# Finer-grained pipelining of a hand-synchronised LoRA FFN kernel: half-chunk weight loads and splits, reordered one-time preparation, and a per-bank output tail

A Trainium2 kernel in raw Bass, reviewed for correctness before it was run.

## The reference

~~~python
import numpy as np
import jax
import jax.numpy as jnp
def _softmax(x, axis=-1):
    return jax.nn.softmax(x, axis=axis)
def _gelu(x):
    return jax.nn.gelu(x, approximate=True)
def _silu(x):
    return jax.nn.silu(x)
def _sigmoid(x):
    return jax.nn.sigmoid(x)
def _layernorm(x, axis=-1, eps=1e-05):
    m = jnp.mean(x, axis=axis, keepdims=True)
    v = jnp.var(x, axis=axis, keepdims=True)
    return (x - m) / jnp.sqrt(v + eps)
def _scatter_add(tgt, idx, src, axis=0):
    return tgt.at[idx].add(src)
def _segment_sum(src, seg, n):
    return jax.ops.segment_sum(src, seg, n)
kernel_name = 'mk_adaln_ffn_d1_seqx_r4_6b18a5'
def setup_inputs(seed: int=0):
    np.random.seed(seed)
    _w = jnp.asarray
    def _rec_inputs():
        import jax
        import jax.numpy as jnp
        _rk = jax.random.key(seed)
        x = -0.000125 + 0.9999 * jax.random.normal(jax.random.fold_in(_rk, 1), (8, 256, 1024), jnp.float32)
        _lenS = 256 - jax.random.randint(jax.random.fold_in(_rk, 7), (8,), 0, max(1, 256 // 4) + 1, jnp.int32)
        _lenS2 = 256 - jax.random.randint(jax.random.fold_in(_rk, 8), (8,), 0, max(1, 256 // 4) + 1, jnp.int32)
        itok_B_3_7 = jax.random.randint(jax.random.fold_in(_rk, 11), (8,), 3, 8, jnp.int32)
        return (x, itok_B_3_7)
    x, itok_B_3_7 = _rec_inputs()
    def _L0_cond_setup():
        import jax, jax.numpy as jnp
        import numpy as np
        MAX_LORAS, OUT, IN = (8, 1024, 1024)
        B, S = (4, 512)
        key = jax.random.key(seed)
        k1, k2, k3 = jax.random.split(key, 3)
        x = jax.random.normal(k1, (B, S, IN), dtype=jnp.float32)
        weight = jax.random.normal(k2, (MAX_LORAS, OUT, IN), dtype=jnp.float32) * 0.02
        adapter_ids = jax.random.randint(k3, (B,), 0, MAX_LORAS, dtype=jnp.int32)
        return {'x': x, 'weight': weight, 'adapter_ids': adapter_ids}
    _L0_cond_all = _L0_cond_setup()
    _L0_cond_in = {k: v for k, v in _L0_cond_all.items() if k in ('weight',)}
    del _L0_cond_all
    def _L0_ffn_setup():
        import jax, jax.numpy as jnp
        import numpy as np
        NUM_EXPERTS = 4
        HIDDEN = 1024
        RANK = 8
        ALPHA = 8.0
        SCALE = ALPHA / RANK
        key = jax.random.key(seed)
        ks = jax.random.split(key, 6)
        B, T, H, E, R = (4, 1024, HIDDEN, NUM_EXPERTS, RANK)
        x = jax.random.normal(ks[0], (B, T, H), dtype=jnp.float32)
        W_up = jax.random.normal(ks[1], (H, H), dtype=jnp.float32) / np.sqrt(H)
        gate_w = jax.random.normal(ks[2], (E, H), dtype=jnp.float32) / np.sqrt(H)
        expert_bias = jnp.zeros((E,), dtype=jnp.float32)
        lora_A = jax.random.normal(ks[3], (E, R, H), dtype=jnp.float32) / np.sqrt(H)
        lora_B = jax.random.normal(ks[4], (E, H, R), dtype=jnp.float32) * 0.01
        return {'x': x, 'W_up': W_up, 'gate_w': gate_w, 'expert_bias': expert_bias, 'lora_A': lora_A, 'lora_B': lora_B}
    _L0_ffn_all = _L0_ffn_setup()
    _L0_ffn_in = {k: v for k, v in _L0_ffn_all.items() if k in ('W_up', 'gate_w', 'expert_bias', 'lora_A', 'lora_B')}
    del _L0_ffn_all
    return {'x': x, 'itok_B_3_7': itok_B_3_7, 'L0_cond_weight': _L0_cond_in['weight'], 'L0_ffn_W_up': _L0_ffn_in['W_up'], 'L0_ffn_gate_w': _L0_ffn_in['gate_w'], 'L0_ffn_expert_bias': _L0_ffn_in['expert_bias'], 'L0_ffn_lora_A': _L0_ffn_in['lora_A'], 'L0_ffn_lora_B': _L0_ffn_in['lora_B']}
def reference(x, itok_B_3_7, L0_cond_weight, L0_ffn_W_up, L0_ffn_gate_w, L0_ffn_expert_bias, L0_ffn_lora_A, L0_ffn_lora_B):
    import jax
    import jax.numpy as jnp
    def _L0_cond_ref(x, weight, adapter_ids):
        import jax, jax.numpy as jnp
        import numpy as np
        MAX_LORAS, OUT, IN = (8, 1024, 1024)
        B, S = (4, 512)
        w = weight[adapter_ids]
        return jnp.einsum('bsi,boi->bso', x, w)
    def _L0_ffn_ref(x, W_up, gate_w, expert_bias, lora_A, lora_B):
        import jax, jax.numpy as jnp
        import numpy as np
        NUM_EXPERTS = 4
        HIDDEN = 1024
        RANK = 8
        ALPHA = 8.0
        SCALE = ALPHA / RANK
        B, T, H = x.shape
        E = gate_w.shape[0]
        x_flat = x.reshape(-1, H)
        logits = x_flat @ gate_w.T + expert_bias
        top1 = jnp.argmax(logits, axis=-1)
        one_hot = jax.nn.one_hot(top1, E, dtype=x_flat.dtype)
        base_out = jnp.einsum('bth,oh->bto', x, W_up)
        z = jnp.einsum('nh,erh->ner', x_flat, lora_A)
        d = jnp.einsum('ner,ehr->neh', z, lora_B) * SCALE
        delta = jnp.einsum('neh,ne->nh', d, one_hot)
        return base_out + delta.reshape(B, T, H)
    x = x + _L0_ffn_ref(_L0_cond_ref(x, L0_cond_weight, itok_B_3_7), L0_ffn_W_up, L0_ffn_gate_w, L0_ffn_expert_bias, L0_ffn_lora_A, L0_ffn_lora_B)
    return x
_drawn_inputs = setup_inputs
def setup_inputs(seed=0):
    import zlib
    import numpy as np
    out = dict(_drawn_inputs(seed))
    spreads = {'L0_ffn_expert_bias': (0.0, 0.8)}
    factors = {'L0_ffn_gate_w': 4.311, 'L0_ffn_lora_A': 3.694, 'L0_ffn_lora_B': 3.695}
    for name, (base, spread) in spreads.items():
        noise = np.random.default_rng([zlib.crc32(name.encode()), seed]).standard_normal(out[name].shape)
        drawn = base * np.exp(spread * noise) if base else spread * noise
        out[name] = jnp.asarray(drawn.astype(out[name].dtype))
    for name, factor in factors.items():
        out[name] = (out[name] * factor).astype(out[name].dtype)
    return out
~~~

## The kernel before

This version passed the check below.

~~~python
from contextlib import ExitStack
import concourse.bass as bass
from concourse import mybir
P = 128
F32 = mybir.dt.float32
F32R = mybir.dt.float32r
I32 = mybir.dt.int32
ALU = mybir.AluOpType
AX_X = mybir.AxisListType.X
def build(nc, xT, x, ids, w, w_up, gl, lora_b, bias, out):
    B, S, H = x.shape
    A = w.shape[0]
    KC = H // P
    OC = H // P
    T = S // P
    E = bias.shape[1]
    ER = lora_b.shape[0]
    R = ER // E
    GL = ER + E
    NW = H + 2 * GL
    RING = 4
    XH = 2
    XK = KC // XH
    CUT = (NW // 3 + 1) // 2 * 2
    BANK_C = H - 2 * CUT
    STEPS = 8
    assert T == 2 and 4 * ER == P and BANK_C + 2 * GL <= 512 and B >= 3
    with ExitStack() as ctx:
        def sb(name, shape, dt=F32):
            return ctx.enter_context(nc.sbuf_tensor(name, shape, dt))
        def sem(name):
            return ctx.enter_context(nc.semaphore(name))
        w_raw = sb("w_raw", [P, RING, KC * P])
        w_hi = sb("w_hi", [P, RING, KC * P], F32R)
        w_lo = sb("w_lo", [P, RING, KC * P], F32R)
        x_raw = sb("x_raw", [P, KC, S])
        x_hilo = sb("x_hilo", [P, KC, 2 * S], F32R)
        up_raw = sb("up_raw", [P, RING, H])
        up_hi = sb("up_hi", [P, OC, NW], F32R)
        up_lo = sb("up_lo", [P, OC, H], F32R)
        gl_raw = sb("gl_raw", [P, OC, GL])
        y_small = sb("y_small", [P, 2, S])
        y_full = sb("y_full", [P, 2, S])
        y_hi = sb("y_hi", [P, OC, S], F32R)
        y_lo = sb("y_lo", [P, OC, S], F32R)
        rows = sb("rows", [P, T, H])
        lb_raw = sb("lb_raw", [P, H])
        lb_parts = sb("lb_parts", [P, H], F32R)
        bias_sb = sb("bias_sb", [P, E])
        rank = sb("rank", [P, E])
        eye_f = sb("eye_f", [P, P])
        eye = sb("eye", [P, P], F32R)
        zlo = sb("zlo", [P, T, GL])
        zg = sb("zg", [P, T, GL])
        lg = sb("lg", [P, T, E])
        lmax = sb("lmax", [P, T])
        score = sb("score", [P, T, E])
        smax = sb("smax", [P, T])
        zm = sb("zm", [P, T, ER])
        z_parts = sb("z_parts", [P, T, P], F32R)
        zT = sb("zT", [P, T, P], F32R)
        ps_y = [ctx.enter_context(nc.psum_tensor(f"ps_y{i}", [P, 512], F32)) for i in range(2)]
        ps_o = [ctx.enter_context(nc.psum_tensor(f"ps_o{t}", [P, 3, 512], F32)) for t in range(T)]
        x_raw_in = [sem(f"x_raw_in{h}") for h in range(XH)]
        w_raw_in = [sem(f"w_raw_in{s}") for s in range(RING)]
        up_raw_in = [sem(f"up_raw_in{s}") for s in range(RING)]
        rows_in = [sem(f"rows_in{t}") for t in range(T)]
        gl_in = sem("gl_in")
        lb_in = sem("lb_in")
        bias_in = sem("bias_in")
        x_hi_ready = sem("x_hi_ready")
        x_ready = sem("x_ready")
        w_hi_ready = sem("w_hi_ready")
        w_ready = sem("w_ready")
        up_hi_ready = sem("up_hi_ready")
        up_ready = sem("up_ready")
        gl_hi_ready = sem("gl_hi_ready")
        gl_ready = sem("gl_ready")
        lb_hi_ready = sem("lb_hi_ready")
        lb_ready = sem("lb_ready")
        eye_step = sem("eye_step")
        eye_ready = sem("eye_ready")
        rank_ready = sem("rank_ready")
        y_done = sem("y_done")
        y_small_ready = sem("y_small_ready")
        y_full_ready = sem("y_full_ready")
        y_hi_ready = sem("y_hi_ready")
        y_ready = sem("y_ready")
        z_done = sem("z_done")
        z_step = sem("z_step")
        z_parts_ready = sem("z_parts_ready")
        zt_done = sem("zt_done")
        zt_ready = sem("zt_ready")
        out_done = sem("out_done")
        out_ready = sem("out_ready")
        stored = [sem(f"stored{t}") for t in range(T)]
        block = ctx.enter_context(nc.Block())
        @block.sync
        def _(sp):
            def adapter(b):
                i = sp.value_load(ids[0:1, b:b + 1] if isinstance(b, int) else ids[0:1, bass.ds(b, 1)])
                i = i + (i < 0) * A
                i = i * (i > -1)
                i = i + (i > A - 1) * (A - 1 - i)
                return sp.snap(i, min_val=0, max_val=A - 1)
            def load_w(b, c, i):
                if not (isinstance(b, int) and b == 0 and c < RING):
                    sp.wait_ge(w_ready, b * OC + c - RING + 1)
                sp.dma_start(w_raw[:, c % RING, :], w[bass.ds(i * OC + c, 1), :, :].rearrange("a p n -> (a p) n")
                             ).then_inc(w_raw_in[c % RING], 16)
            def load_x(b, h):
                if not (isinstance(b, int) and b == 0):
                    sp.wait_ge(x_ready, (b - 1) * XH + h + 1)
                sp.dma_start(x_raw[:, h * XK:(h + 1) * XK, :], xT[b, :, h * XK:(h + 1) * XK, :]
                             ).then_inc(x_raw_in[h], 16)
            def load_up(c):
                if c >= RING:
                    sp.wait_ge(up_ready, c - RING + 1)
                sp.dma_start(up_raw[:, c % RING, :], w_up[c, :, :]).then_inc(up_raw_in[c % RING], 16)
            def load_rows(b, t):
                if not (isinstance(b, int) and b == 0):
                    sp.wait_ge(stored[t], b * 16)
                sp.dma_start(rows[:, t, :], x[b, t * P:(t + 1) * P, :]).then_inc(rows_in[t], 16)
            def store_rows(b, t):
                sp.wait_ge(out_ready, (b * T + t + 1) * 2)
                sp.dma_start(out[b, t * P:(t + 1) * P, :], rows[:, t, :]).then_inc(stored[t], 16)
            load_x(0, 0)
            i = adapter(0)
            load_w(0, 0, i)
            load_x(0, 1)
            for c in range(1, RING):
                load_w(0, c, i)
            sp.dma_start(gl_raw[:, :, :], gl[:, :, :]).then_inc(gl_in, 16)
            for c in range(RING):
                load_up(c)
                load_w(0, RING + c, i)
            for k in range(4):
                sp.dma_start(lb_raw[k * ER:(k + 1) * ER, :], lora_b[:, :]).then_inc(lb_in, 16)
            sp.dma_start(bias_sb[:, :], bias[:, :]).then_inc(bias_in, 16)
            for h in range(XH):
                load_x(1, h)
            i = adapter(1)
            for c in range(RING):
                load_up(RING + c)
            for c in range(RING):
                load_w(1, c, i)
            for t in range(T):
                load_rows(0, t)
            with sp.Fori(0, B - 2) as b:
                i = adapter(b + 1)
                for c in range(RING, OC):
                    load_w(b + 1, c, i)
                for h in range(XH):
                    load_x(b + 2, h)
                for t in range(T):
                    store_rows(b, t)
                i = adapter(b + 2)
                for c in range(RING):
                    load_w(b + 2, c, i)
                for t in range(T):
                    load_rows(b + 1, t)
            i = adapter(B - 1)
            for c in range(RING, OC):
                load_w(B - 1, c, i)
            for t in range(T):
                store_rows(B - 2, t)
            for t in range(T):
                load_rows(B - 1, t)
            for t in range(T):
                store_rows(B - 1, t)
            for t in range(T):
                sp.wait_ge(stored[t], B * 16)
        @block.gpsimd
        def _(pool):
            pool.memset(eye_f[:, :], 0.0).then_inc(eye_step, 1)
            pool.wait_ge(eye_step, 1)
            pool.affine_select(out=eye_f[:, :], in_=eye_f[:, :], compare_op=ALU.not_equal, fill=1.0,
                               base=0, pattern=[[-1, P]], channel_multiplier=1).then_inc(eye_step, 1)
            for e in range(E):
                pool.memset(rank[:, e:e + 1], float(E - e)).then_inc(rank_ready, 1)
        @block.scalar
        def _(act):
            def x_hi(b, h):
                if not (isinstance(b, int) and b == 0):
                    act.wait_ge(y_done, b * OC)
                act.wait_ge(x_raw_in[h], (b + 1) * 16)
                act.copy(x_hilo[:, h * XK:(h + 1) * XK, 0:S], x_raw[:, h * XK:(h + 1) * XK, :]
                         ).then_inc(x_hi_ready, 1)
            def w_hi_part(b, c):
                if not (isinstance(b, int) and b == 0 and c < RING):
                    act.wait_ge(y_done, b * OC + c - RING + 1)
                act.wait_ge(w_raw_in[c % RING], (b * (OC // RING) + c // RING + 1) * 16)
                act.copy(w_hi[:, c % RING, :], w_raw[:, c % RING, :]).then_inc(w_hi_ready, 1)
            def up_hi_part(c):
                act.wait_ge(up_raw_in[c % RING], (c // RING + 1) * 16)
                act.copy(up_hi[:, c, 0:H], up_raw[:, c % RING, :]).then_inc(up_hi_ready, 1)
            def constants():
                act.wait_ge(gl_in, 16)
                act.copy(up_hi[:, :, H:H + GL], gl_raw[:, :, :]).then_inc(gl_hi_ready, 1)
                act.wait_ge(lb_in, 4 * 16)
                act.copy(lb_parts[:, :], lb_raw[:, :]).then_inc(lb_hi_ready, 1)
                act.wait_ge(eye_step, 2)
                act.copy(eye[:, :], eye_f[:, :]).then_inc(eye_ready, 1)
            def batch(b, first=False, last=False):
                for c in range(OC):
                    act.wait_ge(y_done, b * OC + c + 1)
                    act.copy(y_small[:, c % 2, :], ps_y[c % 2][:, S:2 * S]).then_inc(y_small_ready, 1)
                    if c < OC - RING:
                        w_hi_part(b, RING + c)
                    if first:
                        if c == RING - 1:
                            constants()
                        up_hi_part(c)
                    act.wait_ge(y_full_ready, b * OC + c + 1)
                    act.copy(y_hi[:, c, :], y_full[:, c % 2, :]).then_inc(y_hi_ready, 1)
                if not last:
                    for h in range(XH):
                        x_hi(b + 1, h)
                    for c in range(RING):
                        w_hi_part(b + 1, c)
                for t in range(T):
                    act.wait_ge(zt_done, b * T + t + 1)
                    act.copy(zT[:, t, :], ps_y[t][:, 0:P]).then_inc(zt_ready, 1)
            x_hi(0, 0)
            w_hi_part(0, 0)
            x_hi(0, 1)
            for c in range(1, RING):
                w_hi_part(0, c)
            batch(0, first=True)
            with act.Fori(1, B - 1) as b:
                batch(b)
            batch(B - 1, last=True)
        @block.vector
        def _(dve):
            def x_lo(b, h):
                dve.wait_ge(x_hi_ready, b * XH + h + 1)
                part = x_hilo[:, h * XK:(h + 1) * XK, :]
                dve.tensor_tensor(part[:, :, S:2 * S], x_raw[:, h * XK:(h + 1) * XK, :],
                                  part[:, :, 0:S].bitcast(F32), ALU.subtract).then_inc(x_ready, 1)
            def w_lo_part(b, c):
                dve.wait_ge(w_hi_ready, b * OC + c + 1)
                dve.tensor_tensor(w_lo[:, c % RING, :], w_raw[:, c % RING, :],
                                  w_hi[:, c % RING, :].bitcast(F32), ALU.subtract).then_inc(w_ready, 1)
            def up_lo_part(c):
                dve.wait_ge(up_hi_ready, c + 1)
                dve.tensor_tensor(up_lo[:, c, :], up_raw[:, c % RING, :],
                                  up_hi[:, c, 0:H].bitcast(F32), ALU.subtract).then_inc(up_ready, 1)
            def constants():
                dve.wait_ge(gl_hi_ready, 1)
                dve.tensor_tensor(up_hi[:, :, H + GL:NW], gl_raw[:, :, :],
                                  up_hi[:, :, H:H + GL].bitcast(F32), ALU.subtract).then_inc(gl_ready, 1)
                dve.wait_ge(lb_hi_ready, 1)
                for k in (1, 3):
                    part = slice(k * ER, (k + 1) * ER)
                    dve.tensor_tensor(lb_parts[part, :], lb_raw[part, :], lb_parts[part, :].bitcast(F32),
                                      ALU.subtract).then_inc(lb_ready, 1)
            def choose(b, t):
                n = b * T + t
                def link(i, ins):
                    ins.then_inc(z_step, 1)
                    dve.wait_ge(z_step, n * STEPS + i)
                ps = ps_o[t][:, 2, :]
                dve.wait_ge(z_done, n + 1)
                link(1, dve.tensor_copy(zlo[:, t, :], ps[:, BANK_C + GL:BANK_C + 2 * GL]))
                link(2, dve.tensor_tensor(zg[:, t, :], ps[:, BANK_C:BANK_C + GL], zlo[:, t, :], ALU.add))
                link(3, dve.tensor_tensor(lg[:, t, :], zg[:, t, ER:], bias_sb[:, :], ALU.add))
                link(4, dve.reduce_max(lmax[:, t:t + 1], lg[:, t, :], AX_X))
                link(5, dve.scalar_tensor_tensor(score[:, t, :], lg[:, t, :], lmax[:, t:t + 1], rank[:, :],
                                                 ALU.is_ge, ALU.mult))
                link(6, dve.reduce_max(smax[:, t:t + 1], score[:, t, :], AX_X))
                link(7, dve.scalar_tensor_tensor(
                    zm[:, t, :].rearrange("p (e r) -> p e r", r=R),
                    score[:, t, :].unsqueeze(2).to_broadcast([P, E, R]), smax[:, t:t + 1],
                    zg[:, t, 0:ER].rearrange("p (e r) -> p e r", r=R), ALU.is_equal, ALU.mult))
                twice = zm[:, t, :].unsqueeze(1).to_broadcast([P, 2, ER])
                hi = z_parts[:, t, 0:2 * ER].rearrange("p (k n) -> p k n", k=2)
                lo = z_parts[:, t, 2 * ER:].rearrange("p (k n) -> p k n", k=2)
                link(8, dve.tensor_copy(hi, twice))
                dve.tensor_tensor(lo, twice, hi.bitcast(F32), ALU.subtract).then_inc(z_parts_ready, 1)
            def finish(b, t):
                dve.wait_ge(out_done, b * T + t + 1)
                dve.wait_ge(rows_in[t], (b + 1) * 16)
                ab = rows[:, t, 0:2 * CUT].rearrange("p (k n) -> p k n", k=2)
                dve.tensor_tensor(ab, ps_o[t][:, 0:2, 0:CUT], ab, ALU.add).then_inc(out_ready, 1)
                dve.tensor_tensor(rows[:, t, 2 * CUT:], ps_o[t][:, 2, 0:BANK_C], rows[:, t, 2 * CUT:],
                                  ALU.add).then_inc(out_ready, 1)
            def batch(b, first=False, last=False):
                for c in range(OC):
                    dve.wait_ge(y_small_ready, b * OC + c + 1)
                    if c >= 2 or not first:
                        dve.wait_ge(y_hi_ready, b * OC + c - 1)
                    dve.tensor_tensor(y_full[:, c % 2, :], ps_y[c % 2][:, 0:S], y_small[:, c % 2, :],
                                      ALU.add).then_inc(y_full_ready, 1)
                    if c < OC - RING:
                        w_lo_part(b, RING + c)
                    if first:
                        if c == RING - 1:
                            constants()
                        up_lo_part(c)
                    dve.wait_ge(y_hi_ready, b * OC + c + 1)
                    dve.tensor_tensor(y_lo[:, c, :], y_full[:, c % 2, :], y_hi[:, c, :].bitcast(F32),
                                      ALU.subtract).then_inc(y_ready, 1)
                if not last:
                    for h in range(XH):
                        x_lo(b + 1, h)
                    for c in range(RING):
                        w_lo_part(b + 1, c)
                for t in range(T):
                    choose(b, t)
                for t in range(T):
                    finish(b, t)
            x_lo(0, 0)
            w_lo_part(0, 0)
            x_lo(0, 1)
            for c in range(1, RING):
                w_lo_part(0, c)
            dve.wait_ge(bias_in, 16)
            dve.wait_ge(rank_ready, E)
            batch(0, first=True)
            with dve.Fori(1, B - 1) as b:
                batch(b)
            batch(B - 1, last=True)
        @block.tensor
        def _(pe):
            def first_product(b):
                for c in range(OC):
                    pe.wait_ge(w_ready, b * OC + c + 1)
                    if c >= 2:
                        pe.wait_ge(y_full_ready, b * OC + c - 1)
                    for k in range(KC):
                        if c == 0 and k % XK == 0:
                            pe.wait_ge(x_ready, b * XH + k // XK + 1)
                        cols = slice(k * P, (k + 1) * P)
                        pe.matmul(ps_y[c % 2][:, :], w_hi[:, c % RING, cols], x_hilo[:, k, :],
                                  start=(k == 0), stop=False)
                        last = pe.matmul(ps_y[c % 2][:, S:2 * S], w_lo[:, c % RING, cols], x_hilo[:, k, 0:S],
                                         start=False, stop=(k == KC - 1))
                    last.then_inc(y_done, 1)
            def bank_ab(t, c):
                toks = slice(t * P, (t + 1) * P)
                for y, up in ((y_hi, up_hi), (y_hi, up_lo), (y_lo, up_hi)):
                    for k in range(2):
                        pe.matmul(ps_o[t][:, k, 0:CUT], y[:, c, toks], up[:, c, k * CUT:(k + 1) * CUT],
                                  start=(c == 0 and y is y_hi and up is up_hi), stop=False)
            def bank_c(t, c):
                toks = slice(t * P, (t + 1) * P)
                terms = [(y_hi, up_hi, NW), (y_hi, up_lo, H), (y_lo, up_hi, H + GL)]
                for y, up, end in terms if c < OC - 1 else terms[::-1]:
                    last = pe.matmul(ps_o[t][:, 2, 0:end - 2 * CUT], y[:, c, toks], up[:, c, 2 * CUT:end],
                                     start=(c == 0 and end == NW), stop=(c == OC - 1 and end == NW))
                if c == OC - 1:
                    last.then_inc(z_done, 1)
            def transpose_z(b, t):
                pe.wait_ge(z_parts_ready, b * T + t + 1)
                pe.matmul(ps_y[t][:, 0:P], z_parts[:, t, :], eye[:, :], start=True, stop=True
                          ).then_inc(zt_done, 1)
            def add_lora(b, t):
                pe.wait_ge(zt_ready, b * T + t + 1)
                for k, n in enumerate((CUT, CUT, BANK_C)):
                    last = pe.matmul(ps_o[t][:, k, 0:n], zT[:, t, :], lb_parts[:, k * CUT:k * CUT + n],
                                     start=False, stop=True, skip_group_check=(k == 2))
                last.then_inc(out_done, 1)
            with pe.Fori(0, B) as b:
                first_product(b)
                pe.wait_ge(gl_ready, 1)
                for c in range(OC):
                    pe.wait_ge(up_ready, c + 1)
                    pe.wait_ge(y_ready, b * OC + c + 1)
                    bank_ab(0, c)
                    bank_c(0, c)
                for c in range(OC):
                    bank_c(1, c)
                pe.wait_ge(eye_ready, 1)
                transpose_z(b, 0)
                for c in range(OC):
                    if c == OC - 1:
                        transpose_z(b, 1)
                    bank_ab(1, c)
                pe.wait_ge(lb_ready, 2)
                for t in range(T):
                    add_lora(b, t)
def kernel(x, itok_B_3_7, L0_cond_weight, L0_ffn_W_up, L0_ffn_gate_w, L0_ffn_expert_bias, L0_ffn_lora_A,
           L0_ffn_lora_B):
    import numpy as np
    import concourse.bacc as bacc
    from concourse.bass_utils import run_bass_kernel_spmd
    x, ids, w, w_up, gate_w, bias, lora_a, lora_b = (np.asarray(a) for a in (
        x, itok_B_3_7, L0_cond_weight, L0_ffn_W_up, L0_ffn_gate_w, L0_ffn_expert_bias, L0_ffn_lora_A,
        L0_ffn_lora_B))
    B, S, H = x.shape
    A = w.shape[0]
    E, R, _ = lora_a.shape
    C = H // P
    arrays = {
        "xT": x.reshape(B, S, C, P).transpose(0, 3, 2, 1),
        "x": x,
        "ids": ids.reshape(1, B),
        "w": w.reshape(A, C, P, C, P).transpose(0, 1, 4, 3, 2).reshape(A * C, P, H),
        "w_up": w_up.T.reshape(C, P, H),
        "gl": np.concatenate([lora_a.reshape(E * R, H), gate_w]).T.reshape(C, P, E * R + E).transpose(1, 0, 2),
        "lora_b": lora_b.transpose(0, 2, 1).reshape(E * R, H),
        "bias": np.broadcast_to(bias, (P, E)),
    }
    arrays = {k: np.ascontiguousarray(a) for k, a in arrays.items()}
    nc = bacc.Bacc("TRN2", target_bir_lowering=False, num_devices=1)
    args = {k: nc.dram_tensor(f"{k}_dram", a.shape, mybir.dt.from_np(a.dtype), kind="ExternalInput").ap()
            for k, a in arrays.items()}
    out = nc.dram_tensor("out_dram", x.shape, F32, kind="ExternalOutput").ap()
    build(nc, *args.values(), out)
    r = run_bass_kernel_spmd(nc, [{f"{k}_dram": a for k, a in arrays.items()}], core_ids=[0])
    return r.results[0]["out_dram"]
~~~

## The change

The change shortens the start-up and the tail of each batch. Adapter weight chunks are split into hi and lo parts half a chunk at a time, and the first chunk is loaded as two DMAs so the tensor engine can start earlier. The one-time preparation of `up`, the gate and LoRA B moves to later chunks of the first batch. The LoRA product, the residual add and the store of the second token tile proceed bank by bank, with bank 0 of that tile computed last to overlap with the other banks' evacuation.

~~~diff
--- before.py
+++ after.py
@@ -18,10 +18,12 @@
     R = ER // E
     GL = ER + E
     NW = H + 2 * GL
     RING = 4
-    XH = 2
-    XK = KC // XH
+    HALVES = 2
+    HK = KC // HALVES
+    LAST = (2, 1, 0)
+    UP_AFTER = {4: (0,), 5: (1, 2), 6: (3, 4), 7: (5, 6, 7)}
     CUT = (NW // 3 + 1) // 2 * 2
     BANK_C = H - 2 * CUT
     STEPS = 8
     assert T == 2 and 4 * ER == P and BANK_C + 2 * GL <= 512 and B >= 3
@@ -60,9 +62,10 @@
         z_parts = sb("z_parts", [P, T, P], F32R)
         zT = sb("zT", [P, T, P], F32R)
         ps_y = [ctx.enter_context(nc.psum_tensor(f"ps_y{i}", [P, 512], F32)) for i in range(2)]
         ps_o = [ctx.enter_context(nc.psum_tensor(f"ps_o{t}", [P, 3, 512], F32)) for t in range(T)]
-        x_raw_in = [sem(f"x_raw_in{h}") for h in range(XH)]
+        x_raw_in = [sem(f"x_raw_in{h}") for h in range(HALVES)]
+        w_first_in = sem("w_first_in")
         w_raw_in = [sem(f"w_raw_in{s}") for s in range(RING)]
         up_raw_in = [sem(f"up_raw_in{s}") for s in range(RING)]
         rows_in = [sem(f"rows_in{t}") for t in range(T)]
         gl_in = sem("gl_in")
@@ -104,54 +107,65 @@
                 i = i + (i > A - 1) * (A - 1 - i)
                 return sp.snap(i, min_val=0, max_val=A - 1)
             def load_w(b, c, i):
                 if not (isinstance(b, int) and b == 0 and c < RING):
-                    sp.wait_ge(w_ready, b * OC + c - RING + 1)
+                    sp.wait_ge(w_ready, (b * OC + c - RING + 1) * HALVES)
                 sp.dma_start(w_raw[:, c % RING, :], w[bass.ds(i * OC + c, 1), :, :].rearrange("a p n -> (a p) n")
                              ).then_inc(w_raw_in[c % RING], 16)
+            def load_first_w(i, h):
+                part = slice(h * HK * P, (h + 1) * HK * P)
+                sp.dma_start(w_raw[:, 0, part], w[bass.ds(i * OC, 1), :, part].rearrange("a p n -> (a p) n")
+                             ).then_inc(w_first_in if h == 0 else w_raw_in[0], 16)
             def load_x(b, h):
                 if not (isinstance(b, int) and b == 0):
-                    sp.wait_ge(x_ready, (b - 1) * XH + h + 1)
-                sp.dma_start(x_raw[:, h * XK:(h + 1) * XK, :], xT[b, :, h * XK:(h + 1) * XK, :]
+                    sp.wait_ge(x_ready, (b - 1) * HALVES + h + 1)
+                sp.dma_start(x_raw[:, h * HK:(h + 1) * HK, :], xT[b, :, h * HK:(h + 1) * HK, :]
                              ).then_inc(x_raw_in[h], 16)
             def load_up(c):
                 if c >= RING:
                     sp.wait_ge(up_ready, c - RING + 1)
                 sp.dma_start(up_raw[:, c % RING, :], w_up[c, :, :]).then_inc(up_raw_in[c % RING], 16)
             def load_rows(b, t):
                 if not (isinstance(b, int) and b == 0):
-                    sp.wait_ge(stored[t], b * 16)
+                    sp.wait_ge(stored[t], b * 16 * (t + 1))
                 sp.dma_start(rows[:, t, :], x[b, t * P:(t + 1) * P, :]).then_inc(rows_in[t], 16)
             def store_rows(b, t):
-                sp.wait_ge(out_ready, (b * T + t + 1) * 2)
-                sp.dma_start(out[b, t * P:(t + 1) * P, :], rows[:, t, :]).then_inc(stored[t], 16)
+                toks = slice(t * P, (t + 1) * P)
+                if t == 0:
+                    sp.wait_ge(out_ready, b * 6 + 3)
+                    sp.dma_start(out[b, toks, :], rows[:, t, :]).then_inc(stored[t], 16)
+                else:
+                    sp.wait_ge(out_ready, b * 6 + 5)
+                    sp.dma_start(out[b, toks, CUT:], rows[:, t, CUT:]).then_inc(stored[t], 16)
+                    sp.wait_ge(out_ready, b * 6 + 6)
+                    sp.dma_start(out[b, toks, 0:CUT], rows[:, t, 0:CUT]).then_inc(stored[t], 16)
             load_x(0, 0)
             i = adapter(0)
-            load_w(0, 0, i)
+            for h in range(HALVES):
+                load_first_w(i, h)
             load_x(0, 1)
-            for c in range(1, RING):
+            for c in range(1, OC):
                 load_w(0, c, i)
             sp.dma_start(gl_raw[:, :, :], gl[:, :, :]).then_inc(gl_in, 16)
             for c in range(RING):
                 load_up(c)
-                load_w(0, RING + c, i)
             for k in range(4):
                 sp.dma_start(lb_raw[k * ER:(k + 1) * ER, :], lora_b[:, :]).then_inc(lb_in, 16)
             sp.dma_start(bias_sb[:, :], bias[:, :]).then_inc(bias_in, 16)
-            for h in range(XH):
+            for c in range(RING, OC):
+                load_up(c)
+            for h in range(HALVES):
                 load_x(1, h)
             i = adapter(1)
-            for c in range(RING):
-                load_up(RING + c)
             for c in range(RING):
                 load_w(1, c, i)
             for t in range(T):
                 load_rows(0, t)
             with sp.Fori(0, B - 2) as b:
                 i = adapter(b + 1)
                 for c in range(RING, OC):
                     load_w(b + 1, c, i)
-                for h in range(XH):
+                for h in range(HALVES):
                     load_x(b + 2, h)
                 for t in range(T):
                     store_rows(b, t)
                 i = adapter(b + 2)
@@ -168,9 +182,9 @@
                 load_rows(B - 1, t)
             for t in range(T):
                 store_rows(B - 1, t)
             for t in range(T):
-                sp.wait_ge(stored[t], B * 16)
+                sp.wait_ge(stored[t], B * 16 * (t + 1))
         @block.gpsimd
         def _(pool):
             pool.memset(eye_f[:, :], 0.0).then_inc(eye_step, 1)
             pool.wait_ge(eye_step, 1)
@@ -183,21 +197,27 @@
             def x_hi(b, h):
                 if not (isinstance(b, int) and b == 0):
                     act.wait_ge(y_done, b * OC)
                 act.wait_ge(x_raw_in[h], (b + 1) * 16)
-                act.copy(x_hilo[:, h * XK:(h + 1) * XK, 0:S], x_raw[:, h * XK:(h + 1) * XK, :]
+                act.copy(x_hilo[:, h * HK:(h + 1) * HK, 0:S], x_raw[:, h * HK:(h + 1) * HK, :]
                          ).then_inc(x_hi_ready, 1)
             def w_hi_part(b, c):
                 if not (isinstance(b, int) and b == 0 and c < RING):
                     act.wait_ge(y_done, b * OC + c - RING + 1)
-                act.wait_ge(w_raw_in[c % RING], (b * (OC // RING) + c // RING + 1) * 16)
-                act.copy(w_hi[:, c % RING, :], w_raw[:, c % RING, :]).then_inc(w_hi_ready, 1)
+                for h in range(HALVES):
+                    if isinstance(b, int) and (b, c, h) == (0, 0, 0):
+                        act.wait_ge(w_first_in, 16)
+                    else:
+                        act.wait_ge(w_raw_in[c % RING], (b * (OC // RING) + c // RING + 1) * 16)
+                    part = slice(h * HK * P, (h + 1) * HK * P)
+                    act.copy(w_hi[:, c % RING, part], w_raw[:, c % RING, part]).then_inc(w_hi_ready, 1)
             def up_hi_part(c):
                 act.wait_ge(up_raw_in[c % RING], (c // RING + 1) * 16)
                 act.copy(up_hi[:, c, 0:H], up_raw[:, c % RING, :]).then_inc(up_hi_ready, 1)
-            def constants():
+            def gate_hi():
                 act.wait_ge(gl_in, 16)
                 act.copy(up_hi[:, :, H:H + GL], gl_raw[:, :, :]).then_inc(gl_hi_ready, 1)
+            def lora_b_hi():
                 act.wait_ge(lb_in, 4 * 16)
                 act.copy(lb_parts[:, :], lb_raw[:, :]).then_inc(lb_hi_ready, 1)
                 act.wait_ge(eye_step, 2)
                 act.copy(eye[:, :], eye_f[:, :]).then_inc(eye_ready, 1)
@@ -206,16 +226,19 @@
                     act.wait_ge(y_done, b * OC + c + 1)
                     act.copy(y_small[:, c % 2, :], ps_y[c % 2][:, S:2 * S]).then_inc(y_small_ready, 1)
                     if c < OC - RING:
                         w_hi_part(b, RING + c)
-                    if first:
-                        if c == RING - 1:
-                            constants()
-                        up_hi_part(c)
                     act.wait_ge(y_full_ready, b * OC + c + 1)
                     act.copy(y_hi[:, c, :], y_full[:, c % 2, :]).then_inc(y_hi_ready, 1)
+                    if first:
+                        if c == min(UP_AFTER):
+                            gate_hi()
+                        for u in UP_AFTER.get(c, ()):
+                            up_hi_part(u)
+                if first:
+                    lora_b_hi()
                 if not last:
-                    for h in range(XH):
+                    for h in range(HALVES):
                         x_hi(b + 1, h)
                     for c in range(RING):
                         w_hi_part(b + 1, c)
                 for t in range(T):
@@ -232,24 +255,27 @@
             batch(B - 1, last=True)
         @block.vector
         def _(dve):
             def x_lo(b, h):
-                dve.wait_ge(x_hi_ready, b * XH + h + 1)
-                part = x_hilo[:, h * XK:(h + 1) * XK, :]
-                dve.tensor_tensor(part[:, :, S:2 * S], x_raw[:, h * XK:(h + 1) * XK, :],
+                dve.wait_ge(x_hi_ready, b * HALVES + h + 1)
+                part = x_hilo[:, h * HK:(h + 1) * HK, :]
+                dve.tensor_tensor(part[:, :, S:2 * S], x_raw[:, h * HK:(h + 1) * HK, :],
                                   part[:, :, 0:S].bitcast(F32), ALU.subtract).then_inc(x_ready, 1)
             def w_lo_part(b, c):
-                dve.wait_ge(w_hi_ready, b * OC + c + 1)
-                dve.tensor_tensor(w_lo[:, c % RING, :], w_raw[:, c % RING, :],
-                                  w_hi[:, c % RING, :].bitcast(F32), ALU.subtract).then_inc(w_ready, 1)
+                for h in range(HALVES):
+                    dve.wait_ge(w_hi_ready, (b * OC + c) * HALVES + h + 1)
+                    part = slice(h * HK * P, (h + 1) * HK * P)
+                    dve.tensor_tensor(w_lo[:, c % RING, part], w_raw[:, c % RING, part],
+                                      w_hi[:, c % RING, part].bitcast(F32), ALU.subtract).then_inc(w_ready, 1)
             def up_lo_part(c):
                 dve.wait_ge(up_hi_ready, c + 1)
                 dve.tensor_tensor(up_lo[:, c, :], up_raw[:, c % RING, :],
                                   up_hi[:, c, 0:H].bitcast(F32), ALU.subtract).then_inc(up_ready, 1)
-            def constants():
+            def gate_lo():
                 dve.wait_ge(gl_hi_ready, 1)
                 dve.tensor_tensor(up_hi[:, :, H + GL:NW], gl_raw[:, :, :],
                                   up_hi[:, :, H:H + GL].bitcast(F32), ALU.subtract).then_inc(gl_ready, 1)
+            def lora_b_lo():
                 dve.wait_ge(lb_hi_ready, 1)
                 for k in (1, 3):
                     part = slice(k * ER, (k + 1) * ER)
                     dve.tensor_tensor(lb_parts[part, :], lb_raw[part, :], lb_parts[part, :].bitcast(F32),
@@ -277,14 +303,14 @@
                 lo = z_parts[:, t, 2 * ER:].rearrange("p (k n) -> p k n", k=2)
                 link(8, dve.tensor_copy(hi, twice))
                 dve.tensor_tensor(lo, twice, hi.bitcast(F32), ALU.subtract).then_inc(z_parts_ready, 1)
             def finish(b, t):
-                dve.wait_ge(out_done, b * T + t + 1)
                 dve.wait_ge(rows_in[t], (b + 1) * 16)
-                ab = rows[:, t, 0:2 * CUT].rearrange("p (k n) -> p k n", k=2)
-                dve.tensor_tensor(ab, ps_o[t][:, 0:2, 0:CUT], ab, ALU.add).then_inc(out_ready, 1)
-                dve.tensor_tensor(rows[:, t, 2 * CUT:], ps_o[t][:, 2, 0:BANK_C], rows[:, t, 2 * CUT:],
-                                  ALU.add).then_inc(out_ready, 1)
+                for i, k in enumerate(range(3) if t == 0 else LAST):
+                    dve.wait_ge(out_done, (b * T + t) * 3 + i + 1)
+                    part = slice(k * CUT, min((k + 1) * CUT, H))
+                    dve.tensor_tensor(rows[:, t, part], ps_o[t][:, k, 0:part.stop - part.start],
+                                      rows[:, t, part], ALU.add).then_inc(out_ready, 1)
             def batch(b, first=False, last=False):
                 for c in range(OC):
                     dve.wait_ge(y_small_ready, b * OC + c + 1)
                     if c >= 2 or not first:
@@ -292,20 +318,26 @@
                     dve.tensor_tensor(y_full[:, c % 2, :], ps_y[c % 2][:, 0:S], y_small[:, c % 2, :],
                                       ALU.add).then_inc(y_full_ready, 1)
                     if c < OC - RING:
                         w_lo_part(b, RING + c)
-                    if first:
-                        if c == RING - 1:
-                            constants()
-                        up_lo_part(c)
                     dve.wait_ge(y_hi_ready, b * OC + c + 1)
                     dve.tensor_tensor(y_lo[:, c, :], y_full[:, c % 2, :], y_hi[:, c, :].bitcast(F32),
                                       ALU.subtract).then_inc(y_ready, 1)
+                    if first:
+                        if c == min(UP_AFTER):
+                            gate_lo()
+                        for u in UP_AFTER.get(c, ()):
+                            up_lo_part(u)
+                if first:
+                    lora_b_lo()
                 if not last:
-                    for h in range(XH):
+                    for h in range(HALVES):
                         x_lo(b + 1, h)
                     for c in range(RING):
                         w_lo_part(b + 1, c)
+                if first:
+                    dve.wait_ge(bias_in, 16)
+                    dve.wait_ge(rank_ready, E)
                 for t in range(T):
                     choose(b, t)
                 for t in range(T):
                     finish(b, t)
@@ -313,36 +345,35 @@
             w_lo_part(0, 0)
             x_lo(0, 1)
             for c in range(1, RING):
                 w_lo_part(0, c)
-            dve.wait_ge(bias_in, 16)
-            dve.wait_ge(rank_ready, E)
             batch(0, first=True)
             with dve.Fori(1, B - 1) as b:
                 batch(b)
             batch(B - 1, last=True)
         @block.tensor
         def _(pe):
             def first_product(b):
                 for c in range(OC):
-                    pe.wait_ge(w_ready, b * OC + c + 1)
                     if c >= 2:
                         pe.wait_ge(y_full_ready, b * OC + c - 1)
                     for k in range(KC):
-                        if c == 0 and k % XK == 0:
-                            pe.wait_ge(x_ready, b * XH + k // XK + 1)
+                        if k % HK == 0:
+                            pe.wait_ge(w_ready, (b * OC + c) * HALVES + k // HK + 1)
+                            if c == 0:
+                                pe.wait_ge(x_ready, b * HALVES + k // HK + 1)
                         cols = slice(k * P, (k + 1) * P)
                         pe.matmul(ps_y[c % 2][:, :], w_hi[:, c % RING, cols], x_hilo[:, k, :],
                                   start=(k == 0), stop=False)
                         last = pe.matmul(ps_y[c % 2][:, S:2 * S], w_lo[:, c % RING, cols], x_hilo[:, k, 0:S],
                                          start=False, stop=(k == KC - 1))
                     last.then_inc(y_done, 1)
-            def bank_ab(t, c):
+            def bank_ab(t, c, banks=(0, 1)):
                 toks = slice(t * P, (t + 1) * P)
-                for y, up in ((y_hi, up_hi), (y_hi, up_lo), (y_lo, up_hi)):
-                    for k in range(2):
+                for n, (y, up) in enumerate(((y_hi, up_hi), (y_hi, up_lo), (y_lo, up_hi))):
+                    for k in banks:
                         pe.matmul(ps_o[t][:, k, 0:CUT], y[:, c, toks], up[:, c, k * CUT:(k + 1) * CUT],
-                                  start=(c == 0 and y is y_hi and up is up_hi), stop=False)
+                                  start=(c == 0 and n == 0), stop=False)
             def bank_c(t, c):
                 toks = slice(t * P, (t + 1) * P)
                 terms = [(y_hi, up_hi, NW), (y_hi, up_lo, H), (y_lo, up_hi, H + GL)]
                 for y, up, end in terms if c < OC - 1 else terms[::-1]:
@@ -353,14 +384,12 @@
             def transpose_z(b, t):
                 pe.wait_ge(z_parts_ready, b * T + t + 1)
                 pe.matmul(ps_y[t][:, 0:P], z_parts[:, t, :], eye[:, :], start=True, stop=True
                           ).then_inc(zt_done, 1)
-            def add_lora(b, t):
-                pe.wait_ge(zt_ready, b * T + t + 1)
-                for k, n in enumerate((CUT, CUT, BANK_C)):
-                    last = pe.matmul(ps_o[t][:, k, 0:n], zT[:, t, :], lb_parts[:, k * CUT:k * CUT + n],
-                                     start=False, stop=True, skip_group_check=(k == 2))
-                last.then_inc(out_done, 1)
+            def add_lora(t, k):
+                part = slice(k * CUT, min((k + 1) * CUT, H))
+                pe.matmul(ps_o[t][:, k, 0:part.stop - part.start], zT[:, t, :], lb_parts[:, part],
+                          start=False, stop=True, skip_group_check=(k == 2)).then_inc(out_done, 1)
             with pe.Fori(0, B) as b:
                 first_product(b)
                 pe.wait_ge(gl_ready, 1)
                 for c in range(OC):
@@ -374,12 +403,19 @@
                 transpose_z(b, 0)
                 for c in range(OC):
                     if c == OC - 1:
                         transpose_z(b, 1)
-                    bank_ab(1, c)
+                    bank_ab(1, c, (1,))
                 pe.wait_ge(lb_ready, 2)
-                for t in range(T):
-                    add_lora(b, t)
+                pe.wait_ge(zt_ready, b * T + 1)
+                for k in range(3):
+                    add_lora(0, k)
+                pe.wait_ge(zt_ready, b * T + 2)
+                add_lora(1, 2)
+                add_lora(1, 1)
+                for c in range(OC):
+                    bank_ab(1, c, (0,))
+                add_lora(1, 0)
 def kernel(x, itok_B_3_7, L0_cond_weight, L0_ffn_W_up, L0_ffn_gate_w, L0_ffn_expert_bias, L0_ffn_lora_A,
            L0_ffn_lora_B):
     import numpy as np
     import concourse.bacc as bacc
~~~

## The check

The check is the build for the chip, then a run in the instruction-level simulator with its race detector on. The run must end, and the outputs must be finite and agree with the reference within bounds. The ways it can end:

A. it passes
B. a data race: two accesses to the same memory (SBUF, PSUM or DRAM) that nothing orders, a PSUM bank conflict among them
C. a semaphore race: a wait that different increments can meet, or an increment or clear that is not ordered with a wait and can change what the wait sees
D. deadlock or hang: instructions wait on each other for ever, whether the build finds the cycle, the simulator stops, or the run times out
E. NaN or inf turns up in an output or on the way
F. wrong values: finite, but they differ from the reference by more than the check allows
G. a read of memory that was never written or still holds another tile's data, or an access out of bounds
H. the build refuses the kernel: no space, an operand or instruction that the hardware rules do not allow, or a check of the builder such as low-precision accumulation
I. the chip stops the program with an error

## The review, before the run

The numbers used are B=8, OC=KC=8, HK=4, CUT=366, BANK_C=292 and GL=36.

**Output tail, counts.**
- `add_lora` increments `out_done` six times per batch, in the order (0,0),(0,1),(0,2),(1,2),(1,1),(1,0).
- `finish` waits for `(b * T + t) * 3 + i + 1` and takes banks 0,1,2 and then `LAST = (2, 1, 0)`, so the two orders match.
- `out_ready` rises by 6 per batch. At `b * 6 + 5`, banks 2 and 1 of tile 1 are done, which is exactly `rows[:, t, CUT:]`. At `b * 6 + 6`, columns 0:366 are done.
- `stored[1]` gets two +16 increments per batch, and both waits use `b * 16 * (t + 1)`. Both DMAs may be in flight together, but every wait needs the full total, as `lb_in` already does with four DMAs.

**Output tail, PSUM.**
- There are eight banks: two of `ps_y` and three each for the two `ps_o`.
- While DVE reads bank k of `ps_o[t]`, the tensor engine writes another bank.
- `bank_ab(1, c, (0,))` writes bank 0 of `ps_o[1]` while DVE drains banks 2 and 1. DVE reads bank 0 only after the sixth `out_done`.
- `start=(c == 0 and n == 0)` opens each bank's group once, also when `banks` holds one entry. Per the Trainium skill's "PSUM — Partial Sum Buffer", a start clears bits only in its own bank, so the split groups do not disturb each other.
- Reuse in the next batch is held by `pe.wait_ge(y_ready, b * OC + c + 1)`. DVE raises that count only after the previous `finish` in its own order.
- `add_lora(t, 2)` follows `zt_ready`, which follows `choose` reading bank 2.

**Late reads of y and zT.** `bank_ab(1, c, (0,))` now reads `y_hi` and `y_lo` at the very end of the batch. ACT overwrites `y_hi` only after `y_done` of the next batch, which the tensor engine raises after those matmuls. `y_lo` follows `y_hi_ready`. `zT` and `ps_y` are guarded by the two `zt_ready` waits and the next `zt_done`.

**Half chunks.**
- `w_hi_ready` and `w_ready` both rise by two per chunk.
- The waits `(b * OC + c - RING + 1) * HALVES`, `(b * OC + c) * HALVES + h + 1` and `(b * OC + c) * HALVES + k // HK + 1` agree with that.
- Half 0 is columns 0:512, which is k=0..3 in the host layout.
- The first chunk uses `w_first_in` for half 0 and `w_raw_in[0]` for half 1. Slot 0 therefore still reads 16 after chunk 0 and 32 after chunk 4, and chunk 4's load waits for `w_ready >= 2`.
- Slicing before `rearrange("a p n -> (a p) n")` still merges, because a has size 1 and its stride is 128 × 1024.

**Deadlock over the reordered preparation.**
- Loads of w chunks 4..7 need only the lo splits of chunks 0..3, which do not depend on the tensor engine.
- `load_up(4..7)` wait for `up_ready` 1..4. DVE reaches these at c=4 (u=0), c=5 (1,2) and c=6 (3).
- ACT needs up chunk 4 at c=6 and chunks 5..7 at c=7, so each load is released before it is needed.
- The gate DMA has no later dependency.
- `load_x(1, h)` and `load_w(1, c)` come after `load_up(7)`, and ACT asks for them only after its up work.
- `lora_b_hi` waits for `lb_in`, issued before `load_up(4)`.
- The order of u in `UP_AFTER` is 0..7, so `up_ready >= c + 1` names the right chunks.

**Other checks.**
- `bias_in` and `rank_ready` are now waited just before the first `choose`.
- The trip ranges on SP are unchanged, and the final wait on `stored[1]` is 256, the same size as the existing maximum of `w_raw_in`.
- Slices end at `min((k + 1) * CUT, H)`, giving 366, 366 and 292.
- No new SBUF tensor is declared, and no old name (`XH`, `XK`, `constants`) survives.
- The hi/lo product terms are unchanged, and so is the accumulation order within each bank.

**Least trusted place.** The split store in `store_rows` for t=1 deserves the least trust. Two unordered DMAs write interleaved columns of the same DRAM rows, and one reads `rows` while DVE writes the other columns. The column ranges 0:366 and 366:1024 are disjoint, so only a coarse overlap test would object. SBUF already has concurrent disjoint halves in `x_raw`.

Chances: A 90%, B 3%, C 2%, D 2%, E 0.5%, F 1%, G 0.5%, H 0.5%, I 0.5%.

Forecast: A

## The result

The version passed the check.

## Why

The run passed, and the counts below, with B=8 and OC=KC=8, account for it. No run with a part left out is shown, so every statement below of what another count or order would do is reasoning and was not run.

**Half-chunk counts.** ACT and DVE each raise their semaphore twice per chunk. All the waits scale with that: `(b * OC + c - RING + 1) * HALVES` on SP, `(b * OC + c) * HALVES + h + 1` on DVE and `(b * OC + c) * HALVES + k // HK + 1` on the tensor engine. With the old count in `load_w`, chunk 4 would need only `w_ready` 1. It could then overwrite the second half of slot 0 before DVE had split it.

**The first chunk's two DMAs.** Half 0 counts on `w_first_in` and half 1 on `w_raw_in[0]`. Slot 0 therefore reads 16 after chunk 0 and 32 after chunk 4, as the unchanged formula expects. Had both halves used `w_raw_in[0]`, two DMAs in flight could together have met the wait for 16 before half 0 had fully landed.

**Tail order.** In program order the tensor engine issues `add_lora` for (0,0), (0,1), (0,2), then (1,2), (1,1) and, after `bank_ab(1, c, (0,))`, (1,0). DVE takes banks 0, 1, 2 and then `LAST = (2, 1, 0)`, waiting for `(b * T + t) * 3 + i + 1`. The fourth `out_done` thus means bank 2 of tile 1. With tile 1 taken in ascending order, DVE would read bank 0 while its matmuls were still to come.

**Split store.** At `b * 6 + 5`, banks 2 and 1 have filled columns 366:1024, which is `rows[:, t, CUT:]`. At `b * 6 + 6`, columns 0:366 follow. The two DMAs raise `stored[1]` by 32 per batch, and `b * 16 * (t + 1)` asks for all of it. With `b * 16`, the wait could have been met before both stores had landed.

**Late reads of y.** The bank 0 matmuls of tile 1 read `y_hi` and `y_lo` near the end of the batch. ACT rewrites `y_hi` only after `y_done` of the next batch, which the same tensor queue raises later. `y_lo` follows through `y_hi_ready`.

**PSUM reuse.** The next batch's `ps_o` writes stand behind `pe.wait_ge(y_ready, b * OC + c + 1)`, whose increment comes after `finish` on DVE. The next first product cannot disturb the reads of `ps_y` into `zT`, because both `zt_ready` waits come earlier on the tensor engine.

**One-time preparation.** `load_up(4)` needs `up_ready` 1, which DVE gives at c=4. ACT first wants that chunk at c=6. Chunks 5 to 7 need `up_ready` 2 to 4, given by c=6, and ACT wants them at c=7.

**SP stalled between the two stores.** Before trip b reaches `store_rows`, SP has already issued every load that batch b's tail needs. The x halves and w chunks 0 to 3 of batch b+1, and batch b's rows, came earlier. Waiting for `b * 6 + 6` therefore closes no cycle.

The pass does not show whether the new order is faster, nor how much slack each wait has.

## On a chip

The result shown is from the simulator, so a chip run and any gain in speed are not run. The Trainium skill's page "DMA: Bandwidth & Descriptors" says that only the full count of 16 shows that a DMA has landed and that two DMAs in flight on one semaphore can fill each other's count, against which the code waits for their combined total; it also says that transfers below 512 B are read-modify-write; by the code the split rows are 1464 and 2632 bytes. Nothing shown settles how the fp32r hi/lo splitting behaves numerically on silicon.

## The review in hindsight

The forecast was right. The deciding step was matching the two sides of the tail: the review wrote out the `out_done` order of the tensor engine, set it against `range(3)` and `LAST`, and then tied `b * 6 + 5` to columns 366:1024. The factor `t + 1` on `stored`, the doubled `w_ready` and `w_hi_ready` counts, and the separate `w_first_in` were each closed with a number or a line.

There is one gap. The deadlock section covers only the first batch's preparation. The wait of SP on `b * 6 + 6` between two stores, inside the loop, was counted but not traced for a cycle; on SP's order in the loop the review only says that "The trip ranges on SP are unchanged". It closes easily, since every load that batch b's tail needs precedes those stores in SP's order, but unchanged trip ranges alone do not show that. The version before also held SP until the whole tail was added, since its tile 1 store waited for `(b * T + t + 1) * 2`.

The place named least trusted, the split store, held because its column ranges are disjoint and its waits ask for the full total.

## What to carry to other kernels

When one instruction becomes several, recount every wait on its semaphore, including waits on other engines and the final drain, and check that each total still names the same bytes. When two engines share a running count, write out the producer's and the consumer's order side by side. If several DMAs in flight share a semaphore, wait only for the full combined total of all of them, or give each its own. When a read moves later in the loop body, find the next writer of that buffer and the wait that holds it back.
